# A change to a kernel

A Trainium2 kernel in raw Bass. Each change is traced through the code before it is run; then its result is given, and at the end why.

## The inputs

From the reference program:

~~~python
kernel_name = 'mk_adj_preln_d2_adj_r2_1d5219'
_drawn_inputs = setup_inputs
def setup_inputs(seed: int=0):
    np.random.seed(seed)
    _w = jnp.asarray
    def _rec_inputs():
        import jax
        import jax.numpy as jnp
        _gk = jax.random.key(seed)
        x = -0.0002928 + 1 * jax.random.normal(jax.random.fold_in(_gk, 1), (2048, 256), jnp.float32)
        _a = jax.random.bernoulli(jax.random.fold_in(_gk, 2), 0.0078125, (2048, 2048))
        _a = jnp.logical_or(_a, jnp.swapaxes(_a, -1, -2))
        _a = jnp.logical_or(_a, jnp.eye(2048, dtype=bool))
        _af = _a.astype(jnp.float32)
        _af = _af * jax.random.uniform(jax.random.fold_in(_gk, 3), (2048, 2048), jnp.float32, 0.05, 1000000000.0)
        adj = _af
        return (x, adj)
    x, adj = _rec_inputs()
    def _L0_gnn_setup():
        import jax, jax.numpy as jnp
        import numpy as np
        N_HEADS = 4
        N_HIDDEN = 256
        SLOPE = 0.01
        NEG = -1000000000.0
        key = jax.random.key(seed)
        k1, k2, k3, k4 = jax.random.split(key, 4)
        N, F_IN = (4096, 256)
        h = jax.random.normal(k1, (N, F_IN), dtype=jnp.float32)
        W = jax.random.normal(k2, (F_IN, N_HIDDEN * N_HEADS), dtype=jnp.float32) * 0.05
        a = jax.random.normal(k3, (N_HEADS, 2 * N_HIDDEN, 1), dtype=jnp.float32) * 0.05
        adj_mat = jnp.where(jax.random.uniform(k4, (N, N)) < 0.01, 0.0, NEG).astype(jnp.float32)
        return {'h': h, 'adj_mat': adj_mat, 'W': W, 'a': a}
    _L0_gnn_all = _L0_gnn_setup()
    _L0_gnn_in = {k: v for k, v in _L0_gnn_all.items() if k in ('W', 'a')}
    del _L0_gnn_all
    def _L1_gnn_setup():
        import jax, jax.numpy as jnp
        import numpy as np
        N = 4096
        F_IN = 256
        F_OUT = 256
        DENSITY = 0.01
        key = jax.random.key(seed)
        k_x, k_adj, k_w, k_b = jax.random.split(key, 4)
        input_features = jax.random.normal(k_x, (N, F_IN), dtype=jnp.float32)
        adj = (jax.random.uniform(k_adj, (N, N)) < DENSITY).astype(jnp.float32)
        idx = jnp.arange(N)
        adj = adj.at[idx, idx].set(1.0)
        W = jax.random.normal(k_w, (F_IN, F_OUT), dtype=jnp.float32) / np.sqrt(F_IN)
        b = jax.random.normal(k_b, (F_OUT,), dtype=jnp.float32) * 0.01
        return {'input_features': input_features, 'adj': adj, 'W': W, 'b': b}
    _L1_gnn_all = _L1_gnn_setup()
    _L1_gnn_in = {k: v for k, v in _L1_gnn_all.items() if k in ('W', 'b')}
    del _L1_gnn_all
    return {'x': x, 'adj': adj, 'L0_gnn_W': _L0_gnn_in['W'], 'L0_gnn_a': _L0_gnn_in['a'], 'L1_gnn_W': _L1_gnn_in['W'], 'L1_gnn_b': _L1_gnn_in['b']}
def setup_inputs(seed=0):
    import zlib
    import numpy as np
    out = dict(_drawn_inputs(seed))
    spreads = {}
    factors = {'L1_gnn_b': 6.897}
    for name, (base, spread) in spreads.items():
        noise = np.random.default_rng([zlib.crc32(name.encode()), seed]).standard_normal(out[name].shape)
        drawn = base * np.exp(spread * noise) if base else spread * noise
        out[name] = jnp.asarray(drawn.astype(out[name].dtype))
    for name, factor in factors.items():
        out[name] = (out[name] * factor).astype(out[name].dtype)
    return out
~~~

## The kernel

This version passes the check below. Parts that the changes do not touch are left out, as marked.

~~~python
from contextlib import ExitStack
import concourse.bass as bass
from concourse import mybir
P = 128
N = 2048
F = 256
HEADS = 4
NB = N // P
FK = F // P
UNITS = NB * HEADS
CH = N // 2
CB = CH // P
SLOPE = 0.01
EPS = 1e-5
# ... lines 15 to 25 stand in the diff
    with ctx:
        where = {"": (nc.sbuf_base + 63) // 64 * 64}
        def size(shape, dt):
# ... lines 29 to 35 stand in the diff
            where[""] = at + (size(shape, dt) + 31) // 32 * 32
            assert where[""] <= nc.sbuf_usable_end, name
            return nc.alloc_sbuf_tensor_at(name, shape, dt, offset=at)
        def alias(name, shape, dt, over, skip=0):
            return nc.alloc_sbuf_tensor_at(name, shape, dt, offset=where[over] + skip)
        D = place("dst_rows", [P, HEADS, N], fp32)
        AT = place("mask_t", [P, NB, N], u8)
        H = place("h_split", [P, NB, 2 * F], f32r)
        W = place("w0_split", [P, FK, HEADS, 2 * F], f32r)
# ... lines 45 to 50 stand in the diff
        UT = place("u_t", [P, 2, F], f32r)
        W1 = place("w1", [P, FK, F], fp32)
        B1 = place("b1_rows", [P, F], fp32)
        XR = place("x_res", [P, F], fp32)
        XS = place("x_sum", [P, F], fp32)
        X1 = place("x1", [P, F], fp32)
        HN1 = place("x1_norm", [P, F], fp32)
# ... lines 58 to 63 stand in the diff
        rinv = place("row_inv", [P, HEADS], fp32)
        stat = place("stat", [P, 6], fp32)
        mv = place("mean_var", [P, 2], fp32)
        veps = place("var_eps", [P, 1], fp32)
        rstd = place("rstd", [P, 1], fp32)
        power = place("power", [P, NB], fp32)
        deg = place("deg", [P, NB], fp32)
        rdeg = place("rdeg", [P, NB], fp32)
        XA = alias("x_all", [P, NB, F], fp32, "logits")
        WR = alias("w0_raw", [P, FK, HEADS, F], fp32, "adj_dst")
# ... lines 74 to 96 stand in the diff
        def sem(name):
            return ctx.enter_context(nc.semaphore(name))
        x_in = [sem(f"x_in{g}") for g in range(4)]
        w0_in, a0_in, w1_in, b1_in = sem("w0_in"), sem("a0_in"), sem("w1_in"), sem("b1_in")
# ... lines 101 to 113 stand in the diff
        probs_ready = sem("probs_ready")
        rinv_ready = sem("rinv_ready")
        chunk_transposed = sem("chunk_transposed")
        hi_ready, lo_ready = sem("hi_ready"), sem("lo_ready")
        chunk_multiplied = sem("chunk_multiplied")
# ... lines 119 to 125 stand in the diff
        norm1_ready, h1_transposed, h1_ready, hid_summed, hid_ready = (
            sem("norm1_ready"), sem("h1_transposed"), sem("h1_ready"), sem("hid_summed"),
            sem("hid_ready"))
        hid_hi_ready, hid_lo_ready = sem("hid_hi_ready"), sem("hid_lo_ready")
        cast_ready, out_summed, out_half_ready = sem("cast_ready"), sem("out_summed"), sem("out_half_ready")
# ... lines 131 to 137 stand in the diff
            for ib in range(first):
# ... lines 139 to 142 left out
        def final(ib):
            return isinstance(ib, int) and ib == NB - 1
        block = ctx.enter_context(nc.Block())
        @block.sync
        def _(sp):
            for g in range(4):
                sp.dma_start(XA[:, 4 * g:4 * g + 4, :], blocks(x)[:, 4 * g:4 * g + 4, :]).then_inc(x_in[g], 16)
            sp.dma_start(AB[:, :, :].rearrange("p h d -> p (h d)"), a0.rearrange("h d o -> (h d o)").partition_broadcast(P)).then_inc(a0_in, 16)
            sp.dma_start(WR[:, :, :, :], w0.rearrange("(k p) (h d) -> p k h d", p=P, h=HEADS)).then_inc(w0_in, 16)
# ... lines 152 to 157 stand in the diff
            def store_x1(b):
                sp.wait_ge(x1_ready, b + 1)
# ... lines 160 to 167 stand in the diff
                if not isinstance(ib, int) or ib >= 1:
# ... lines 169 to 181 stand in the diff
                sp.dma_start(out[bass.ds(ib * P, P), :], OUT[:, j, :]).then_inc(out_stored[j], 16)
            with sp.Fori(0, NB // 2) as pair:
                for j in range(2):
                    store(2 * pair + j, j)
            for j in range(2):
                sp.wait_ge(out_stored[j], 8 * NB)
        @block.gpsimd
        def _(pool):
            nc.gpsimd.memset(ident[:, :], 0.0).then_inc(zeroed, 1)
            nc.gpsimd.memset(power[:, :], -0.5).then_inc(power_ready, 1)
# ... lines 192 to 211 stand in the diff
                pool.wait_ge(veps_ready, b + 1)
# ... lines 213 to 253 stand in the diff
                                     bias=src[:, bass.ds(u, 1)]).then_inc(relu_ready, 1)
            def exp(u, h):
                act.wait_ge(logits_ready, u + 1)
                if not isinstance(u, int) or u >= HEADS:
                    act.wait_ge(rinv_ready, u - HEADS + 1)
                nc.scalar.activation(E[:, h % 2, :], E[:, h % 2, :], ACT.Exp, scale=-1.0,
                                     bias=nmax[:, h:h + 1], accum_out=rsum[:, h:h + 1]).then_inc(probs_ready, 1)
# ... lines 261 to 265 left out
            def u_half(v, h):
                act.wait_ge(rinv_ready, v + 1)
                if not isinstance(v, int) or v >= 1:
                    act.wait_ge(u_ready, v)
                act.wait_ge(chunk_multiplied, 2 * v + 2)
                nc.scalar.activation(UH[:, :], ACC[h % 2][:, F:2 * F], ACT.Copy,
                                     scale=rinv[:, h:h + 1]).then_inc(half_ready, 1)
            def ut_high(v):
                if not isinstance(v, int) or v >= 1:
                    act.wait_ge(w_multiplied, v)
                act.wait_ge(u_transposed, v + 1)
                nc.scalar.activation(UT[:, 0, :], PM[:, 0:F], ACT.Copy).then_inc(ut_hi_ready, 1)
            def h1_relu(b):
                if not isinstance(b, int) or b >= 1:
                    act.wait_ge(hid_summed, b)
                act.wait_ge(h1_transposed, b + 1)
                nc.scalar.activation(HT1[:, :, :], PM[:, 0:F].rearrange("p (k c) -> p k c", k=FK),
                                     ACT.Relu).then_inc(h1_ready, 1)
# ... lines 284 to 299 stand in the diff
                    relu_term(u + 3, (h + 3) % 4)
# ... lines 301 to 307 left out
            def body(ib):
# ... lines 309 to 332 stand in the diff
                    act.wait_ge(out_sum_ready, ib - 1)
                act.wait_ge(out_summed, ib + 1)
                if not isinstance(ib, int):
                    act.sem_inc(passed_act, 1)
                nc.scalar.activation(OH[:, j, :], ACC[j][:, F:2 * F], ACT.Copy,
                                     scale=rdeg[:, bass.ds(ib, 1)]).then_inc(out_half_ready, 1)
# ... lines 339 to 342 left out
            with act.Fori(1, NB // 2 - 1) as pair:
                for j in range(2):
                    out_half(2 * pair + j, j)
                    cast(2 * pair + j + 2, j)
            for j in range(2):
                out_half(NB - 2 + j, j)
        @block.tensor
# ... lines 350 to 356 stand in the diff
                    for k in range(FK):
                        c = (b * FK + k) * P
# ... lines 359 to 389 stand in the diff
                    last = nc.tensor.transpose(PP[m][:, j * P:(j + 1) * P], E[:, e, c:c + P], ident[:, :])
                last.then_inc(chunk_transposed, 1)
            def multiply(k, h, c):
                n = (2 * h + c) % 4
                acc = ACC[h % 2]
# ... lines 395 to 403 left out
            def transpose_u(v):
                pe.wait_ge(u_ready, v + 1)
                for k in range(FK):
                    last = nc.tensor.transpose(PM[:, k * P:(k + 1) * P], U[:, k * P:(k + 1) * P], ident[:, :])
                last.then_inc(u_transposed, 1)
# ... lines 409 to 418 left out
            def transpose_h1(b):
                pe.wait_ge(norm1_ready, b + 1)
                for k in range(FK):
                    last = nc.tensor.transpose(PM[:, k * P:(k + 1) * P], HN1[:, k * P:(k + 1) * P], ident[:, :])
                last.then_inc(h1_transposed, 1)
            def hidden(b):
                pe.wait_ge(h1_ready, b + 1)
                for k in range(FK):
                    last = nc.tensor.matmul(PM[:, 0:F], HT1[:, k, :], W1[:, k, :],
                                            start=(k == 0), stop=(k == FK - 1))
                last.then_inc(hid_summed, 1)
            def slot(ib, h):
                u = 4 * ib + h
                m0, m1 = chunk_buffers(h)
                if has(u + 1):
                    pe.wait_ge(probs_ready, u + 2)
                    pe.wait_ge(lo_ready, 2 * u + 2 if h in (0, 3) else 2 * u + 1)
                    transpose_chunk((u + 1, 0), (h + 1) % 2, m0)
# ... lines 437 to 450 stand in the diff
                    elif h == 3:
                        pe.wait_ge(mask_ready, 2 * ib + 3)
                    else:
                        pe.wait_ge(lo_ready, 2 * u + 2)
                    transpose_chunk((u + 1, 1), (h + 1) % 2, m1)
# ... lines 456 to 480 stand in the diff
            def body(ib):
# ... lines 482 to 510 stand in the diff
        @block.vector
        def _(vec):
            chain = [0]
            def link(ins):
# ... lines 515 to 568 stand in the diff
                    vec.sem_inc(passed_vec, 1)
                nc.vector.tensor_tensor_reduce(out=E[:, h % 2, :], in0=E[:, h % 2, :], in1=B[:, h % 2, :],
                                               scale=-1.0, scalar=3.0e38, op0=ALU.add, op1=ALU.min,
                                               accum_out=nmax[:, h:h + 1]).then_inc(logits_ready, 1)
# ... lines 573 to 579 left out
            def u_sum(v, h):
                if not isinstance(v, int) or v >= 1:
                    vec.wait_ge(u_transposed, v)
                vec.wait_ge(half_ready, v + 1)
                nc.vector.scalar_tensor_tensor(U[:, :], ACC[h % 2][:, 0:F], rinv[:, h:h + 1], UH[:, :],
                                               ALU.mult, ALU.add).then_inc(u_ready, 1)
            def ut_low(v):
# ... lines 587 to 596 stand in the diff
                if not isinstance(b, int) or b >= 1:
                    vec.wait_ge(x1_stored, 16 * b)
                nc.vector.tensor_tensor(XS[:, :], PO[:, F:2 * F], XR[:, :], ALU.add).then_inc(x_sum_ready, 1)
                vec.wait_ge(x_sum_ready, b + 1)
                nc.vector.tensor_tensor(X1[:, :], PO[:, 0:F], XS[:, :], ALU.add).then_inc(x1_ready, 1)
# ... lines 602 to 609 left out
            def norm1(b):
                vec.wait_ge(rstd_ready, b + 1)
                if not isinstance(b, int) or b >= 1:
                    vec.wait_ge(h1_transposed, b)
                nc.vector.tensor_scalar(HN1[:, :], X1[:, :], mv[:, 0:1], rstd[:, 0:1], ALU.subtract, ALU.mult)\
                    .then_inc(norm1_ready, 1)
            def hidden(b):
                if not isinstance(b, int) or b >= 1:
                    vec.wait_ge(hid_stored, 16 * b)
                vec.wait_ge(hid_summed, b + 1)
                nc.vector.tensor_tensor(HID[:, :], PM[:, 0:F], B1[:, :], ALU.add).then_inc(hid_ready, 1)
# ... lines 621 to 638 stand in the diff
                    low(2 * u + 3, (2 * h + 3) % 4, m1)
# ... lines 640 to 645 stand in the diff
            low(0, 0, 1)
            low(1, 1, 0)
            mask(0, 1, 1)
            def body(ib):
# ... lines 650 to 660 stand in the diff
                vec.wait_ge(deg_ready, ib + 1)
# ... lines 662 to 676 stand in the diff
                if not isinstance(ib, int) or ib >= 2:
# ... lines 678 to 715 left out
~~~

## The check

Each version is built for the chip and then run in the instruction-level simulator with its race detector on. The run must end, and the outputs must be finite and agree with the reference within bounds. A version can fail by a data race, a semaphore race, a deadlock, NaN or inf, wrong values, a read of memory that it has not written, or a refusal by the build. The simulator fills memory that was never written with NaN and refuses most reads of bytes that still belong to an earlier tile.

## Change 1, to the kernel above

~~~diff
--- before.py
+++ after.py
@@ -15,11 +15,13 @@
 def gnn_kernel(nc, x, adj, w0, a0, w1, b1, out):
     fp32 = mybir.dt.float32
     f32r = mybir.dt.float32r
+    bf16 = mybir.dt.bfloat16
     u8 = mybir.dt.uint8
     ALU = mybir.AluOpType
     ACT = mybir.ActivationFunctionType
     x1_dram = nc.dram_tensor("x1_scratch", (N, F), fp32, kind="Internal").ap()
     hid_dram = nc.dram_tensor("hidden_scratch", (N, F), fp32, kind="Internal").ap()
+    dst_dram = nc.dram_tensor("dst_scratch", (HEADS, NB, P), fp32, kind="Internal").ap()
     def blocks(t):
         return t.rearrange("(b p) f -> p b f", p=P)
     ctx = ExitStack()
@@ -29,7 +31,7 @@
             n = 1
             for s in shape[1:]:
                 n *= s
-            return n * {fp32: 4, f32r: 4, u8: 1}[dt]
+            return n * {fp32: 4, f32r: 4, bf16: 2, u8: 1}[dt]
         def place(name, shape, dt):
             at = where[""]
             where[name] = at
@@ -45,6 +47,7 @@
         E = place("logits", [P, 2, N], fp32)
         B = place("adj_dst", [P, 2, N], fp32)
         ADJ = place("adj_rows", [P, N], fp32)
+        MR = place("mask_rows", [P, N], bf16)
         PT = place("probs_t", [P, 4, 2, CH], f32r)
         U = place("u_rows", [P, F], fp32)
         UH = place("u_half", [P, F], fp32)
@@ -58,6 +61,7 @@
         HT1 = place("h1_t", [P, FK, P], fp32)
         HID = place("hidden", [P, F], fp32)
         ident = place("ident", [P, P], fp32)
+        ident_b = place("ident_b", [P, P], bf16)
         src = place("src_bias", [P, UNITS], fp32)
         nmax = place("neg_max", [P, HEADS], fp32)
         rsum = place("row_sum", [P, HEADS], fp32)
@@ -74,23 +78,32 @@
         AB = alias("a_rows", [P, HEADS, 2 * F], fp32, "adj_dst", 4 * N)
         HT = alias("h_t", [P, FK, N], fp32, "probs_t")
         o = 4 * FK * N
-        WDB = alias("wa_dst_cols", [P, FK, HEADS, P], fp32, "probs_t", o)
-        o += 4 * FK * HEADS * P
         WA = alias("wa", [P, FK, 2, HEADS], fp32, "probs_t", o)
         o += 4 * FK * 2 * HEADS
         JUNK = alias("junk", [P, F], fp32, "probs_t", o)
         o += 4 * F
         ST = alias("x_stats", [P, NB, 6], fp32, "probs_t", o)
         o += 4 * NB * 6
-        LN = alias("ln_terms", [P, 8, NB], fp32, "probs_t", o)
-        HIN = alias("hidden_in", [P, NB, F], fp32, "logits")
-        X1R = alias("x1_in", [P, NB, F], fp32, "adj_dst")
+        MV = alias("x_mean_var", [P, NB, 2], fp32, "probs_t", o)
+        o += 4 * NB * 2
+        VE = alias("x_var_eps", [P, NB], fp32, "probs_t", o)
+        o += 4 * NB
+        RS = alias("x_rstd", [P, NB], fp32, "probs_t", o)
+        o += 4 * NB
+        MB = alias("x_bias", [P, NB], fp32, "probs_t", o)
+        o += 4 * NB
+        DC = alias("dst_cols", [P, NB, HEADS], fp32, "probs_t", o)
+        o += 4 * NB * HEADS
+        DR = alias("dst_block_rows", [NB * HEADS, P], fp32, "probs_t", o)
+        HIN = alias("hidden_in", [P, NB, F], fp32, "adj_dst")
+        X1R = alias("x1_in", [P, NB, F], fp32, "logits")
         OH = alias("out_half", [P, 2, F], fp32, "adj_rows")
         OS = alias("out_sum", [P, 2, F], fp32, "adj_rows", 8 * F)
         OUT = alias("out_rows", [P, 2, F], fp32, "adj_rows", 16 * F)
         def psum(name, cols):
             return ctx.enter_context(nc.psum_tensor(name, [P, cols], fp32))
         PP = [psum(f"ps_chunk{i}", CH) for i in range(2)]
+        PB = [t[:, 0:CH // 2].bitcast(bf16) for t in PP]
         ACC = [psum(f"ps_acc{i}", 2 * F) for i in range(2)]
         PO = psum("ps_out", 2 * F)
         PM = psum("ps_misc", 2 * F)
@@ -101,13 +114,17 @@
         adj_in, xres_in = sem("adj_in"), sem("xres_in")
         x1_stored, hid_stored = sem("x1_stored"), sem("hid_stored")
         hid_in, x1_in, out_stored = sem("hid_in"), sem("x1_in"), [sem("out_stored0"), sem("out_stored1")]
+        dst_stored, dst_in = sem("dst_stored"), [sem(f"dst_in{h}") for h in range(HEADS)]
         zeroed, ident_ready, power_ready = sem("zeroed"), sem("ident_ready"), sem("power_ready")
+        ident_b_ready = sem("ident_b_ready")
         vec_step = sem("vec_step")
-        stats_ready, x_rstd_ready = sem("stats_ready"), sem("x_rstd_ready")
-        norm_ready, h_hi_ready, h_lo_ready = sem("norm_ready"), sem("h_hi_ready"), sem("h_lo_ready")
+        x_var_ready, x_rstd_ready, x_bias_ready = sem("x_var_ready"), sem("x_rstd_ready"), sem("x_bias_ready")
+        h_ready, h_hi_ready, h_lo_ready = sem("h_ready"), sem("h_hi_ready"), sem("h_lo_ready")
         h_transposed, ht_ready = sem("h_transposed"), sem("ht_ready")
-        wa_ready, wdb_ready, w_hi_ready, w_lo_ready = sem("wa_ready"), sem("wdb_ready"), sem("w_hi_ready"), sem("w_lo_ready")
-        src_summed, src_ready, d_summed, d_ready = sem("src_summed"), sem("src_ready"), sem("d_summed"), sem("d_ready")
+        wa_ready, w_hi_ready, w_lo_ready = sem("wa_ready"), sem("w_hi_ready"), sem("w_lo_ready")
+        sd_summed, src_ready, dst_cols_ready = sem("sd_summed"), sem("src_ready"), sem("dst_cols_ready")
+        dst_transposed, dst_rows_ready = sem("dst_transposed"), sem("dst_rows_ready")
+        adj_dst0_ready = sem("adj_dst0_ready")
         adj_dst_ready = sem("adj_dst_ready")
         relu_ready = sem("relu_ready")
         logits_ready = sem("logits_ready")
@@ -119,7 +136,8 @@
         half_ready, u_ready = sem("half_ready"), sem("u_ready")
         u_transposed, ut_hi_ready, ut_lo_ready = sem("u_transposed"), sem("ut_hi_ready"), sem("ut_lo_ready")
         w_multiplied = sem("w_multiplied")
-        adj_transposed, mask_ready = sem("adj_transposed"), sem("mask_ready")
+        mask_rows_ready = sem("mask_rows_ready")
+        mask_transposed, mask_ready = sem("mask_transposed"), sem("mask_ready")
         x_sum_ready, x1_ready, stat_ready, mv_ready, veps_ready, rstd_ready = (
             sem("x_sum_ready"), sem("x1_ready"), sem("stat_ready"), sem("mv_ready"),
             sem("veps_ready"), sem("rstd_ready"))
@@ -131,7 +149,9 @@
         deg_ready, rdeg_ready, out_sum_ready, out_ready = (
             sem("deg_ready"), sem("rdeg_ready"), sem("out_sum_ready"), sem("out_ready"))
         passed_vec, passed_act, passed_pool = sem("passed_vec"), sem("passed_act"), sem("passed_pool")
-        HSPLIT = [(0, 5), (5, 10), (10, 15)]
+        HALF = NB // 2
+        BACK = NB - 2
+        HSPLIT = [(0, HALF), (HALF, BACK)]
         def has(u):
             return not isinstance(u, int) or 0 <= u < UNITS
         def block_loop(eng, body, first=2):
@@ -152,6 +172,13 @@
             sp.dma_start(ADJ[:, :], adj[0:P, :]).then_inc(adj_in, 16)
             sp.dma_start(W1[:, :, :], w1.rearrange("(k p) f -> p k f", p=P)).then_inc(w1_in, 16)
             sp.dma_start(B1[:, :], b1.partition_broadcast(P)).then_inc(b1_in, 16)
+            sp.wait_ge(dst_rows_ready, 1)
+            for h in range(HEADS):
+                sp.dma_start(dst_dram[h, :, :], DR[h * NB:(h + 1) * NB, :]).then_inc(dst_stored, 16)
+            sp.wait_ge(dst_stored, 16 * HEADS)
+            for h in range(HEADS):
+                sp.dma_start(D[:, h, :], dst_dram[h, :, :].rearrange("b p -> (b p)").partition_broadcast(P))\
+                    .then_inc(dst_in[h], 16)
             def store_hidden(b):
                 sp.wait_ge(hid_ready, b + 1)
                 sp.dma_start(hid_dram[bass.ds(b * P, P), :], HID[:, :]).then_inc(hid_stored, 16)
@@ -160,8 +187,8 @@
                 sp.dma_start(x1_dram[bass.ds(b * P, P), :], X1[:, :]).then_inc(x1_stored, 16)
             def body(ib):
                 if not final(ib):
-                    sp.wait_ge(adj_dst_ready, 4 * ib + 4)
-                    sp.wait_ge(adj_transposed, 2 * ib + 2)
+                    sp.wait_ge(adj_dst_ready, 4 * ib + 3)
+                    sp.wait_ge(mask_rows_ready, ib + 1)
                     sp.dma_start(ADJ[:, :], adj[bass.ds((ib + 1) * P, P), :]).then_inc(adj_in, 16)
                 if not isinstance(ib, int) or ib >= 2:
                     store_hidden(ib - 2)
@@ -169,13 +196,12 @@
                     store_x1(ib - 1)
                 sp.dma_start(XR[:, :], x[bass.ds(ib * P, P), :]).then_inc(xres_in, 16)
             block_loop(sp, body)
-            store_hidden(NB - 2)
+            sp.wait_ge(hid_stored, 16 * BACK)
+            sp.wait_ge(logits_ready, UNITS)
+            sp.dma_start(HIN[:, 0:BACK, :], blocks(hid_dram)[:, 0:BACK, :]).then_inc(hid_in, 16)
             store_x1(NB - 1)
-            sp.wait_ge(hid_stored, 16 * (NB - 1))
+            sp.wait_ge(x1_stored, 16 * NB)
             sp.wait_ge(chunk_transposed, 2 * UNITS)
-            sp.dma_start(HIN[:, 0:NB - 1, :], blocks(hid_dram)[:, 0:NB - 1, :]).then_inc(hid_in, 16)
-            sp.wait_ge(x1_stored, 16 * NB)
-            sp.wait_ge(logits_ready, UNITS)
             sp.dma_start(X1R[:, :, :], blocks(x1_dram)).then_inc(x1_in, 16)
             def store(ib, j):
                 sp.wait_ge(out_ready, ib + 1)
@@ -192,20 +218,23 @@
             pool.wait_ge(zeroed, 1)
             nc.gpsimd.affine_select(out=ident[:, :], in_=ident[:, :], compare_op=ALU.not_equal, fill=1.0,
                                     base=0, pattern=[[-1, P]], channel_multiplier=1).then_inc(ident_ready, 1)
+            nc.gpsimd.tensor_copy(ident_b[:, :], ident[:, :]).then_inc(ident_b_ready, 1)
             pool.wait_ge(power_ready, 1)
-            pool.wait_ge(stats_ready, 1)
-            nc.gpsimd.tensor_tensor(LN[:, 7, :], LN[:, 6, :], power[:, :], ALU.pow).then_inc(x_rstd_ready, 1)
+            for g in range(4):
+                c = slice(4 * g, 4 * g + 4)
+                pool.wait_ge(x_var_ready, g + 1)
+                nc.gpsimd.tensor_tensor(RS[:, c], VE[:, c], power[:, c], ALU.pow).then_inc(x_rstd_ready, 1)
             def adj_dst(ib, h):
                 u = 4 * ib + h
                 if h == 0:
                     pool.wait_ge(adj_in, 16 * (ib + 1))
                 if isinstance(u, int) and u < HEADS:
-                    pool.wait_ge(d_ready, 2 * h + 2)
+                    pool.wait_ge(dst_in[h], 16)
                 if not isinstance(u, int) or u >= 2:
                     pool.wait_ge(logits_ready, u - 1)
                     pool.sem_inc(passed_pool, 1)
-                elif u == 0:
-                    pool.wait_ge(w_lo_ready, 1)
+                elif u == 1:
+                    pool.wait_ge(adj_in, 16)
                     pool.wait_ge(wa_ready, 1)
                 nc.gpsimd.tensor_tensor(B[:, h % 2, :], ADJ[:, :], D[:, h, :], ALU.add).then_inc(adj_dst_ready, 1)
             def rstd_of(b):
@@ -213,41 +242,49 @@
                 pool.sem_inc(passed_pool, 1)
                 nc.gpsimd.tensor_tensor(rstd[:, :], veps[:, :], power[:, 0:1], ALU.pow).then_inc(rstd_ready, 1)
             def body(ib):
-                adj_dst(ib, 0)
-                if not isinstance(ib, int) or ib >= 2:
-                    rstd_of(ib - 2)
-                for h in range(1, HEADS):
-                    adj_dst(ib, h)
+                for h in range(HEADS):
+                    if not isinstance(ib, int) or ib + h >= 1:
+                        adj_dst(ib, h)
+                    if h == 1 and (not isinstance(ib, int) or ib >= 2):
+                        rstd_of(ib - 2)
             block_loop(pool, body)
             rstd_of(NB - 2)
             rstd_of(NB - 1)
         @block.scalar
         def _(act):
             for g in range(4):
-                act.wait_ge(norm_ready, 4 * g + 4)
-                nc.scalar.activation(H[:, 4 * g:4 * g + 4, 0:F], XA[:, 4 * g:4 * g + 4, :],
-                                     ACT.Relu).then_inc(h_hi_ready, 1)
+                act.wait_ge(x_bias_ready, g + 1)
+                for b in range(4 * g, 4 * g + 4):
+                    last = nc.scalar.activation(XA[:, b, :], XA[:, b, :], ACT.Relu, scale=RS[:, b:b + 1],
+                                                bias=MB[:, b:b + 1])
+                last.then_inc(h_ready, 1)
             for g in range(4):
                 act.wait_ge(h_transposed, g + 1)
                 nc.scalar.activation(
                     HT[:, :, 4 * g * P:(4 * g + 4) * P].rearrange("p k (b c) -> p b k c", b=4),
                     PP[g % 2][:, :].rearrange("p (b k c) -> p b k c", b=4, k=FK),
-                    ACT.Relu).then_inc(ht_ready, 1)
-            act.wait_ge(src_summed, 1)
-            nc.scalar.activation(src[:, :], PM[:, 0:UNITS], ACT.Copy, scale=-(1.0 - SLOPE)).then_inc(src_ready, 1)
-            for n in range(2 * HEADS):
-                act.wait_ge(d_summed, n + 1)
-                nc.scalar.activation(D[:, n // 2, (n % 2) * CH:(n % 2 + 1) * CH], PP[n % 2][:, :],
-                                     ACT.Copy).then_inc(d_ready, 1)
+                    ACT.Copy).then_inc(ht_ready, 1)
+            for g in range(4):
+                nc.scalar.activation(H[:, 4 * g:4 * g + 4, 0:F], XA[:, 4 * g:4 * g + 4, :],
+                                     ACT.Copy).then_inc(h_hi_ready, 1)
+            act.wait_ge(sd_summed, 1)
+            sd = PM[:, 0:NB * 2 * HEADS].rearrange("p (b s h) -> p b s h", s=2, h=HEADS)
+            nc.scalar.activation(DC[:, :, :].rearrange("p b h -> p h b") if False else DC[:, :, :],
+                                 sd[:, :, 1, :], ACT.Copy).then_inc(dst_cols_ready, 1)
+            nc.scalar.activation(src[:, :].rearrange("p (b h) -> p b h", h=HEADS), sd[:, :, 0, :], ACT.Copy,
+                                 scale=-(1.0 - SLOPE)).then_inc(src_ready, 1)
+            act.wait_ge(dst_transposed, 1)
+            nc.scalar.activation(DR[:, :], ACC[0][0:NB * HEADS, 0:P], ACT.Copy).then_inc(dst_rows_ready, 1)
             def relu_term(u, h):
                 if isinstance(u, int) and u < 2:
                     if u == 0:
                         act.wait_ge(src_ready, 1)
+                        act.wait_ge(h_hi_ready, 4)
                         act.wait_ge(h_lo_ready, 4)
                 else:
                     act.wait_ge(chunk_transposed, 2 * u - 2)
                 if isinstance(u, int) and u < HEADS:
-                    act.wait_ge(d_ready, 2 * u + 2)
+                    act.wait_ge(dst_in[u], 16)
                 if not isinstance(u, int):
                     act.sem_inc(passed_act, 1)
                 nc.scalar.activation(E[:, h % 2, :], D[:, h, :], ACT.Relu, scale=-(1.0 - SLOPE),
@@ -284,16 +321,16 @@
             def slot(ib, h):
                 u = 4 * ib + h
                 m0, m1 = chunk_buffers(h)
-                if h == 3 and (not isinstance(ib, int) or ib >= 1):
-                    h1_relu(ib - 1)
+                if has(u - 2):
+                    ut_high(u - 2)
                 if has(u + 1):
                     high(2 * u + 2, (2 * h + 2) % 4, m0)
-                if has(u - 1):
-                    u_half(u - 1, (h - 1) % 4)
                 if has(u + 2):
                     exp(u + 2, (h + 2) % 4)
                 if has(u - 1):
-                    ut_high(u - 1)
+                    u_half(u - 1, (h - 1) % 4)
+                if h == 3 and (not isinstance(ib, int) or ib >= 1):
+                    h1_relu(ib - 1)
                 if has(u + 1):
                     high(2 * u + 3, (2 * h + 3) % 4, m1)
                 if has(u + 3):
@@ -309,24 +346,32 @@
                 for h in range(HEADS):
                     slot(ib, h)
             block_loop(act, body)
-            u_half(UNITS - 1, 3)
-            ut_high(UNITS - 1)
             def cast(ib, j):
                 if not isinstance(ib, int) or ib >= 2:
                     act.wait_ge(out_summed, ib - 1)
                     act.sem_inc(passed_act, 1)
+                elif isinstance(ib, int):
+                    act.wait_ge(chunk_multiplied, 2 * UNITS - 3 + ib)
                 nc.scalar.activation(PT[:, j, :, :].rearrange("p t (b c) -> p (t b) c", c=P),
                                      AT[:, :, bass.ds(ib * P, P)], ACT.Copy).then_inc(cast_ready, 1)
+            def hidden_high(lo, hi, rows):
+                nc.scalar.activation(H[:, lo:hi, 0:F], rows, ACT.Copy).then_inc(hid_hi_ready, 1)
             act.wait_ge(mask_ready, 2 * NB)
+            cast(0, 0)
+            ut_high(UNITS - 2)
+            act.wait_ge(hid_in, 16)
+            act.wait_ge(chunk_multiplied, 2 * UNITS - 1)
+            hidden_high(*HSPLIT[0], HIN[:, 0:HALF, :])
+            u_half(UNITS - 1, 3)
             act.wait_ge(chunk_multiplied, 2 * UNITS)
-            cast(0, 0)
-            act.wait_ge(hid_in, 16)
-            for lo, hi in HSPLIT:
-                nc.scalar.activation(H[:, lo:hi, 0:F], HIN[:, lo:hi, :], ACT.Copy).then_inc(hid_hi_ready, 1)
+            hidden_high(*HSPLIT[1], HIN[:, HALF:BACK, :])
+            ut_high(UNITS - 1)
             cast(1, 1)
+            act.wait_ge(hid_ready, NB - 1)
+            hidden_high(NB - 2, NB - 1, HID[:, :])
             h1_relu(NB - 1)
             act.wait_ge(hid_ready, NB)
-            nc.scalar.activation(H[:, NB - 1, 0:F], HID[:, :], ACT.Copy).then_inc(hid_hi_ready, 1)
+            hidden_high(NB - 1, NB, HID[:, :])
             def out_half(ib, j):
                 act.wait_ge(rdeg_ready, ib + 1)
                 if not isinstance(ib, int) or ib >= 2:
@@ -350,7 +395,7 @@
         def _(pe):
             pe.wait_ge(ident_ready, 1)
             for g in range(4):
-                pe.wait_ge(norm_ready, 4 * g + 4)
+                pe.wait_ge(h_ready, g + 1)
                 if g >= 2:
                     pe.wait_ge(ht_ready, g - 1)
                 for b in range(4):
@@ -359,31 +404,25 @@
                         last = nc.tensor.transpose(PP[g % 2][:, c:c + P], XA[:, 4 * g + b, k * P:(k + 1) * P],
                                                    ident[:, :])
                 last.then_inc(h_transposed, 1)
-            pe.wait_ge(ht_ready, 4)
             pe.wait_ge(wa_ready, 1)
             for b in range(NB):
+                if b % 4 == 0:
+                    pe.wait_ge(ht_ready, b // 4 + 1)
                 for k in range(FK):
-                    last = nc.tensor.matmul(PM[:, 4 * b:4 * b + 4], HT[:, k, b * P:(b + 1) * P], WA[:, k, 0, :],
+                    c = b * 2 * HEADS
+                    last = nc.tensor.matmul(PM[:, c:c + 2 * HEADS], HT[:, k, b * P:(b + 1) * P], WA[:, k, :, :],
                                             start=(k == 0), stop=(k == FK - 1))
-            last.then_inc(src_summed, 1)
-            pe.wait_ge(wdb_ready, 1)
-            for n in range(2 * HEADS):
-                h, c = n // 2, (n % 2) * CH
-                if n >= 2:
-                    pe.wait_ge(d_ready, n - 1)
-                for q in range(2):
-                    for k in range(FK):
-                        last = nc.tensor.matmul(PP[n % 2][:, q * 512:(q + 1) * 512], WDB[:, k, h, :],
-                                                HT[:, k, c + q * 512:c + (q + 1) * 512],
-                                                start=(k == 0), stop=(k == FK - 1))
-                last.then_inc(d_summed, 1)
-            def adj_chunk(ib, a, m):
+            last.then_inc(sd_summed, 1)
+            pe.wait_ge(dst_cols_ready, 1)
+            nc.tensor.transpose(ACC[0][0:NB * HEADS, 0:P], DC[:, :, :].rearrange("p b h -> p (b h)"),
+                                ident[:, :]).then_inc(dst_transposed, 1)
+            def mask_chunk(ib, a, m):
                 if a == 0:
-                    pe.wait_ge(adj_in, 16 * (ib + 1))
+                    pe.wait_ge(mask_rows_ready, ib + 1)
                 for j in range(CB):
                     c = a * CH + j * P
-                    last = nc.tensor.transpose(PP[m][:, j * P:(j + 1) * P], ADJ[:, c:c + P], ident[:, :])
-                last.then_inc(adj_transposed, 1)
+                    last = nc.tensor.transpose(PB[m][:, j * P:(j + 1) * P], MR[:, c:c + P], ident_b[:, :])
+                last.then_inc(mask_transposed, 1)
             def transpose_chunk(k, e, m):
                 for j in range(CB):
                     c = (k[1]) * CH + j * P
@@ -437,14 +476,14 @@
                 if not isinstance(u, int) or u >= 2:
                     pe.wait_ge(u_ready, u - 1)
                 multiply(2 * u, h, 0)
-                if has(u - 1):
-                    if h == 0 and (not isinstance(ib, int) or ib >= 2):
-                        pe.wait_ge(hid_ready, ib - 1)
-                    elif h == 3 and (not isinstance(ib, int) or ib >= 1):
-                        pe.wait_ge(h1_ready, ib)
-                    elif not isinstance(u, int) or u > 1:
-                        pe.wait_ge(ut_lo_ready, u - 1)
-                    transpose_u(u - 1)
+                if has(u - 2):
+                    if h == 2 and (not isinstance(ib, int) or ib >= 1):
+                        pe.wait_ge(x1_ready, ib)
+                    multiply_w(u - 2, (h - 2) % 4)
+                if h == 3 and (not isinstance(ib, int) or ib >= 1):
+                    transpose_h1(ib - 1)
+                if h == 0 and (not isinstance(ib, int) or ib >= 2):
+                    hidden(ib - 2)
                 if has(u + 1):
                     if h == 0:
                         pe.wait_ge(mask_ready, 2 * ib + 2)
@@ -456,25 +495,21 @@
                 multiply(2 * u + 1, h, 1)
                 if h >= 2 and not final(ib):
                     pe.wait_ge(lo_ready, 2 * u + 3)
-                    adj_chunk(ib + 1, h - 2, h - 2)
+                    mask_chunk(ib + 1, h - 2, h - 2)
                 if has(u - 1):
-                    if h == 1 and (not isinstance(ib, int) or ib >= 1):
-                        pe.wait_ge(x1_ready, ib)
-                    multiply_w(u - 1, (h - 1) % 4)
-                if not isinstance(ib, int) or ib >= 1:
-                    if h == 2:
-                        transpose_h1(ib - 1)
-                    if h == 3:
-                        hidden(ib - 1)
-            pe.wait_ge(d_ready, 2 * HEADS - 1)
-            adj_chunk(0, 0, 0)
-            pe.wait_ge(d_ready, 2 * HEADS)
+                    if h == 3 and (not isinstance(ib, int) or ib >= 1):
+                        pe.wait_ge(h1_ready, ib)
+                    if h == 0 and (not isinstance(ib, int) or ib >= 2):
+                        pe.wait_ge(hid_ready, ib - 1)
+                    transpose_u(u - 1)
+            pe.wait_ge(ident_b_ready, 1)
+            mask_chunk(0, 0, 0)
             pe.wait_ge(probs_ready, 1)
             transpose_chunk((0, 0), 0, 1)
             pe.wait_ge(mask_ready, 1)
             transpose_chunk((0, 1), 0, 0)
             pe.wait_ge(lo_ready, 1)
-            adj_chunk(0, 1, 1)
+            mask_chunk(0, 1, 1)
             pe.wait_ge(w_lo_ready, 1)
             pe.wait_ge(h_lo_ready, 4)
             pe.wait_ge(w1_in, 16)
@@ -482,29 +517,33 @@
                 for h in range(HEADS):
                     slot(ib, h)
             block_loop(pe, body)
+            def aggregate(ib, j, lo=0, hi=NB):
+                if lo == 0:
+                    pe.wait_ge(cast_ready, ib + 1)
+                    if not isinstance(ib, int) or ib >= 2:
+                        pe.wait_ge(out_sum_ready, ib - 1)
+                mask_cols = PT[:, j, :, :].rearrange("p t (b c) -> p (t b) c", c=P)
+                for b in range(lo, hi):
+                    last = nc.tensor.matmul(ACC[j][:, :], mask_cols[:, b, :], H[:, b, :],
+                                            start=(b == 0), stop=(b == NB - 1))
+                if hi == NB:
+                    last.then_inc(out_summed, 1)
+            multiply_w(UNITS - 2, 2)
+            hidden(NB - 2)
             pe.wait_ge(hid_ready, NB - 1)
             transpose_u(UNITS - 1)
+            pe.wait_ge(hid_lo_ready, 1)
+            aggregate(0, 0, 0, HALF)
             multiply_w(UNITS - 1, 3)
+            pe.wait_ge(hid_lo_ready, 2)
+            aggregate(0, 0, HALF, BACK)
             transpose_h1(NB - 1)
+            aggregate(1, 1, 0, HALF)
             hidden(NB - 1)
-            def aggregate(ib, j):
-                pe.wait_ge(cast_ready, ib + 1)
-                if not isinstance(ib, int) or ib >= 2:
-                    pe.wait_ge(out_sum_ready, ib - 1)
-                stat_t = PT[:, j, :, :].rearrange("p t (b c) -> p (t b) c", c=P)
-                for b in range(NB):
-                    if isinstance(ib, int) and ib == 0:
-                        for n, (lo, _) in enumerate(HSPLIT):
-                            if b == lo:
-                                pe.wait_ge(hid_lo_ready, n + 1)
-                        if b == NB - 1:
-                            pe.wait_ge(hid_lo_ready, len(HSPLIT) + 1)
-                    last = nc.tensor.matmul(ACC[j][:, :], stat_t[:, b, :], H[:, b, :],
-                                            start=(b == 0), stop=(b == NB - 1))
-                last.then_inc(out_summed, 1)
-            pe.wait_ge(u_ready, UNITS)
-            aggregate(0, 0)
-            aggregate(1, 1)
+            aggregate(1, 1, HALF, BACK)
+            pe.wait_ge(hid_lo_ready, 4)
+            aggregate(0, 0, BACK, NB)
+            aggregate(1, 1, BACK, NB)
             with pe.Fori(1, NB // 2) as pair:
                 for j in range(2):
                     aggregate(2 * pair + j, j)
@@ -515,54 +554,55 @@
                 chain[0] += 1
                 ins.then_inc(vec_step, 1)
                 vec.wait_ge(vec_step, chain[0])
-            for b in range(NB):
-                if b % 4 == 0:
-                    vec.wait_ge(x_in[b // 4], 16)
-                last = nc.vector.bn_stats(ST[:, b, :], XA[:, b, :])
-            link(last)
-            me, qe, mo, qo = (ST[:, :, i] for i in (1, 2, 4, 5))
-            nc.vector.tensor_tensor(LN[:, 0, :], me, mo, ALU.add)
-            nc.vector.tensor_tensor(LN[:, 2, :], qe, qo, ALU.add)
-            link(nc.vector.tensor_tensor(LN[:, 1, :], me, mo, ALU.subtract))
-            nc.vector.tensor_tensor(LN[:, 3, :], LN[:, 1, :], LN[:, 1, :], ALU.mult)
-            nc.vector.tensor_scalar(LN[:, 5, :], LN[:, 0, :], 0.5, None, ALU.mult)
-            link(nc.vector.tensor_scalar(LN[:, 4, :], LN[:, 2, :], 1.0 / F, EPS, ALU.mult, ALU.add))
-            nc.vector.scalar_tensor_tensor(LN[:, 6, :], LN[:, 3, :], 0.25, LN[:, 4, :], ALU.mult,
-                                           ALU.add).then_inc(stats_ready, 1)
+            for g in range(4):
+                c = slice(4 * g, 4 * g + 4)
+                vec.wait_ge(x_in[g], 16)
+                for b in range(4 * g, 4 * g + 4):
+                    last = nc.vector.bn_stats(ST[:, b, :], XA[:, b, :])
+                link(last)
+                for b in range(4 * g, 4 * g + 4):
+                    last = nc.vector.bn_aggr(MV[:, b, :], ST[:, b, :])
+                link(last)
+                nc.vector.tensor_scalar(VE[:, c], MV[:, c, 1], EPS, None, ALU.add).then_inc(x_var_ready, 1)
+            for g in range(4):
+                c = slice(4 * g, 4 * g + 4)
+                vec.wait_ge(x_rstd_ready, g + 1)
+                nc.vector.scalar_tensor_tensor(MB[:, c], MV[:, c, 0], -1.0, RS[:, c], ALU.mult, ALU.mult)\
+                    .then_inc(x_bias_ready, 1)
             vec.wait_ge(w0_in, 16)
             vec.wait_ge(a0_in, 16)
             for k in range(FK):
                 for s in range(2):
                     for h in range(HEADS):
-                        if k or s or h:
-                            vec.wait_ge(vec_step, chain[0])
-                        ins = nc.vector.tensor_tensor_reduce(
+                        link(nc.vector.tensor_tensor_reduce(
                             out=JUNK[:, :], in0=WR[:, k, h, :], in1=AB[:, h, s * F:(s + 1) * F], scale=1.0,
-                            scalar=0.0, op0=ALU.mult, op1=ALU.add, accum_out=WA[:, k, s, h:h + 1])
-                        chain[0] += 1
-                        ins.then_inc(vec_step, 1)
-            vec.wait_ge(vec_step, chain[0])
+                            scalar=0.0, op0=ALU.mult, op1=ALU.add, accum_out=WA[:, k, s, h:h + 1]))
             vec.sem_inc(wa_ready, 1)
-            vec.wait_ge(x_rstd_ready, 1)
-            for b in range(NB):
-                nc.vector.tensor_scalar(XA[:, b, :], XA[:, b, :], LN[:, 5, b:b + 1], LN[:, 7, b:b + 1],
-                                        ALU.subtract, ALU.mult).then_inc(norm_ready, 1)
-            for k in range(FK):
-                last = nc.vector.tensor_copy(WDB[:, k, :, :], WA[:, k, 1, :].unsqueeze(2).to_broadcast([P, HEADS, P]))
-            last.then_inc(wdb_ready, 1)
             for g in range(4):
                 vec.wait_ge(h_hi_ready, g + 1)
-                nc.vector.scalar_tensor_tensor(H[:, 4 * g:4 * g + 4, F:2 * F], XA[:, 4 * g:4 * g + 4, :], 0.0,
-                                               H[:, 4 * g:4 * g + 4, 0:F], ALU.max, ALU.subtract).then_inc(h_lo_ready, 1)
+                nc.vector.tensor_tensor(H[:, 4 * g:4 * g + 4, F:2 * F], XA[:, 4 * g:4 * g + 4, :],
+                                        H[:, 4 * g:4 * g + 4, 0:F], ALU.subtract).then_inc(h_lo_ready, 1)
             for k in range(FK):
                 link(nc.vector.tensor_scalar(W[:, k, :, 0:F], WR[:, k, :, :], 1.0 / HEADS, None, ALU.mult))
                 last = nc.vector.scalar_tensor_tensor(W[:, k, :, F:2 * F], WR[:, k, :, :], 1.0 / HEADS,
                                                       W[:, k, :, 0:F], ALU.mult, ALU.subtract)
             last.then_inc(w_lo_ready, 1)
             vec.wait_ge(b1_in, 16)
+            def mask_rows(ib):
+                vec.wait_ge(adj_in, 16 * (ib + 1))
+                if not isinstance(ib, int) or ib >= 1:
+                    vec.wait_ge(mask_transposed, 2 * ib)
+                nc.vector.tensor_scalar(MR[:, :], ADJ[:, :], 0.0, None, ALU.not_equal).then_inc(mask_rows_ready, 1)
+            mask_rows(0)
+            vec.wait_ge(w_lo_ready, 1)
+            vec.wait_ge(dst_in[0], 16)
+            nc.vector.tensor_tensor(B[:, 0, :], ADJ[:, :], D[:, 0, :], ALU.add).then_inc(adj_dst0_ready, 1)
             def logits(u, h):
                 vec.wait_ge(relu_ready, u + 1)
-                vec.wait_ge(adj_dst_ready, u + 1)
+                if isinstance(u, int) and u == 0:
+                    vec.wait_ge(adj_dst0_ready, 1)
+                else:
+                    vec.wait_ge(adj_dst_ready, u)
                 if not isinstance(u, int) or u >= HEADS:
                     vec.wait_ge(probs_ready, u - HEADS + 1)
                 if not isinstance(u, int):
@@ -587,10 +627,10 @@
                 vec.wait_ge(ut_hi_ready, v + 1)
                 nc.vector.tensor_tensor(UT[:, 1, :], PM[:, 0:F], UT[:, 0, :], ALU.subtract).then_inc(ut_lo_ready, 1)
             def mask(ib, a, m):
-                vec.wait_ge(adj_transposed, 2 * ib + a + 1)
+                vec.wait_ge(mask_transposed, 2 * ib + a + 1)
                 nc.vector.tensor_scalar(AT[:, a * CB:(a + 1) * CB, bass.ds(ib * P, P)],
-                                        PP[m][:, :].rearrange("p (b c) -> p b c", c=P), 0.0, None,
-                                        ALU.not_equal).then_inc(mask_ready, 1)
+                                        PB[m].rearrange("p (b c) -> p b c", c=P), 1.0, None,
+                                        ALU.mult).then_inc(mask_ready, 1)
             def x1_block(b):
                 vec.wait_ge(xres_in, 16 * (b + 1))
                 vec.wait_ge(w_multiplied, 4 * b + 4)
@@ -621,18 +661,18 @@
             def slot(ib, h):
                 u = 4 * ib + h
                 m0, m1 = chunk_buffers(h)
-                if h == 0 and (not isinstance(ib, int) or ib >= 2):
-                    hidden(ib - 2)
+                if has(u - 2):
+                    ut_low(u - 2)
                 if has(u + 2):
                     logits(u + 2, (h + 2) % 4)
                 if has(u + 1):
                     low(2 * u + 2, (2 * h + 2) % 4, m0)
+                if h == 1 and not final(ib):
+                    mask_rows(ib + 1)
                 if has(u - 1):
                     u_sum(u - 1, (h - 1) % 4)
-                if h == 1 and (not isinstance(ib, int) or ib >= 1):
-                    x1_block(ib - 1)
-                if has(u - 1):
-                    ut_low(u - 1)
+                if h == 0 and (not isinstance(ib, int) or ib >= 2):
+                    hidden(ib - 2)
                 if h == 2 and (not isinstance(ib, int) or ib >= 1):
                     norm1(ib - 1)
                 if has(u + 1):
@@ -640,6 +680,8 @@
                 row_inverse(u, h)
                 if h >= 2 and not final(ib):
                     mask(ib + 1, h - 2, h - 2)
+                if h == 1 and (not isinstance(ib, int) or ib >= 1):
+                    x1_block(ib - 1)
             logits(0, 0)
             mask(0, 0, 0)
             logits(1, 1)
@@ -650,11 +692,6 @@
                 for h in range(HEADS):
                     slot(ib, h)
             block_loop(vec, body, first=3)
-            hidden(NB - 2)
-            u_sum(UNITS - 1, 3)
-            ut_low(UNITS - 1)
-            x1_block(NB - 1)
-            norm1(NB - 1)
             def degree(ib):
                 nc.vector.tensor_reduce(deg[:, bass.ds(ib, 1)], AT[:, bass.ds(ib, 1), :], mybir.AxisListType.XY,
                                         ALU.add).then_inc(deg_ready, 1)
@@ -662,15 +699,22 @@
                 if not isinstance(ib, int):
                     vec.sem_inc(passed_vec, 1)
                 nc.vector.reciprocal(rdeg[:, bass.ds(ib, 1)], deg[:, bass.ds(ib, 1)]).then_inc(rdeg_ready, 1)
+            def hidden_low(n, lo, hi, rows):
+                vec.wait_ge(hid_hi_ready, n)
+                nc.vector.tensor_tensor(H[:, lo:hi, F:2 * F], rows, H[:, lo:hi, 0:F],
+                                        ALU.subtract).then_inc(hid_lo_ready, 1)
+            ut_low(UNITS - 2)
+            hidden(NB - 2)
             vec.wait_ge(hid_in, 16)
-            for n, (lo, hi) in enumerate(HSPLIT):
-                vec.wait_ge(hid_hi_ready, n + 1)
-                nc.vector.tensor_tensor(H[:, lo:hi, F:2 * F], HIN[:, lo:hi, :], H[:, lo:hi, 0:F],
-                                        ALU.subtract).then_inc(hid_lo_ready, 1)
+            hidden_low(1, *HSPLIT[0], HIN[:, 0:HALF, :])
+            u_sum(UNITS - 1, 3)
+            ut_low(UNITS - 1)
+            hidden_low(2, *HSPLIT[1], HIN[:, HALF:BACK, :])
+            x1_block(NB - 1)
+            norm1(NB - 1)
+            hidden_low(3, NB - 2, NB - 1, HID[:, :])
             hidden(NB - 1)
-            vec.wait_ge(hid_hi_ready, len(HSPLIT) + 1)
-            nc.vector.tensor_tensor(H[:, NB - 1, F:2 * F], HID[:, :], H[:, NB - 1, 0:F],
-                                    ALU.subtract).then_inc(hid_lo_ready, 1)
+            hidden_low(4, NB - 1, NB, HID[:, :])
             degree(0)
             vec.wait_ge(x1_in, 16)
             def finish(ib, j):
~~~

### Trace

1. Hunks in diff order:
   - bf16, `dst_dram`, `MR` and `ident_b` are added. `WDB` and `LN` go, and `MV`, `VE`, `RS`, `MB`, `DC` and `DR` are placed in `probs_t`. `HIN` and `X1R` swap regions, and `PB` views `PP` as bf16.
   - Semaphores are renamed and `HSPLIT` becomes (0,8),(8,14).
   - SP: the dst round trip through DRAM, new ADJ reload waits, and a tail without `store_hidden(NB - 2)`.
   - Pool: a copy into `ident_b`, rstd by groups, and unit 0 dropped from `adj_dst`.
   - ScalarE: Relu in place on `XA`, then `DC`, `src` and `DR`, with slots reordered.
   - TensorE: one src/dst matmul per block, bf16 mask transposes, and a split aggregate.
   - VectorE: `bn_aggr`, `mask_rows`, unit 0's B, and a new tail.

2. Alias space in `probs_t` (4*2*1024*4 = 32768 bytes). HT 16384 + WA 64 + JUNK 1024 + ST 384 + MV 128 + VE, RS and MB 192 + DC 256 + DR 512 = 18944. `o` advances after each one except the last, so nothing overlaps. `PB[m]` is 512 fp32 columns, which is 1024 bf16 or 2 KiB, one bank. A bf16 transpose into PSUM keeps its input dtype, and unit-step 128-element runs are even, as the Trainium skill's PSUM page requires.

3. Does unit 0's B overwrite `WR` early? VectorE waits `w_lo_ready` 1 and `dst_in[0]` 16, then writes `B[:, 0, :]`, the 8192 bytes of `WR`. Pool's unit 1 writes the `AB` half after `wa_ready`. `logits(u)` waits `adj_dst_ready` >= u: unit 1 needs 1, unit 63 needs 63, and Pool gives 63 in all. ADJ is reloaded at `4 * ib + 3`. For ib = 0 that means unit 3, which waited `logits_ready` 2, behind `adj_dst0_ready`. Closed.

4. Is dst in the right row order? `DC` is [p, b, h] and is transposed as `"p b h -> p (b h)"`, so row b*4+h holds (b, h). SP sends `DR[h * NB:(h + 1) * NB, :]`, for h = 0 rows 0 to 15, which are blocks 0 to 3 with all four heads. `D[:, h, :]` is therefore scrambled. Does that reach the output? Raw `adj` is added to the logits. Each row has about 33 nonzero entries up to 1e9, with gaps near 1e7, while fp32 there steps by 64. Terms of a few units vanish and the softmax is one-hot. The indexing is wrong, yet these inputs most likely hide it.

5. `ident_b`: who writes `ident` before it is read? Pool runs the memset with `.then_inc(zeroed, 1)`, `pool.wait_ge(zeroed, 1)`, then `affine_select(out=ident ...).then_inc(ident_ready, 1)`. The added next line is `nc.gpsimd.tensor_copy(ident_b[:, :], ident[:, :]).then_inc(ident_b_ready, 1)`. No `pool.wait_ge(ident_ready, 1)` stands between. The next Pool wait, `power_ready`, comes after the copy. The Trainium skill's GPSIMD page states that completion gates only what waits on the semaphore and does not hold back the next Pool instruction. Its stale case concerns partitions written by another core, and here each core reads its own partitions. Program order alone is nevertheless all that links this read to the write, with no completion wait.

6. Does the same kernel order such pairs by semaphore elsewhere? On Pool itself, memset to `affine_select` waits `zeroed`. On VectorE, `XS` to `X1` waits `x_sum_ready`, and `JUNK` rewrites are each chained through `vec_step`. New pairs obey this as well: `ST` to `MV` to `VE` go through `link`, and ScalarE's Relu on `XA` precedes its Copy to H through `h_ready`, TensorE and `h_transposed` 4. The `ident_b` copy is the lone pair without a wait, so a detector that asks for these waits has an unordered write and read of `ident`, 512 bytes per partition, at the very start.

7. First mask consumers: TensorE waits `ident_b_ready` 1 and `mask_rows_ready` 1. `mask_rows(ib + 1)` waits `adj_in` 16*(ib+2) and `mask_transposed` 2*(ib+1), both supplied: slots 2 and 3 of block ib-1 gave the latter. `PP[0]` was drained by `ht_ready` 4. These are sound.

8. Tail: is `HID` counted correctly? SP stores `store_hidden(ib - 2)` for ib = 2 to 15, which is b = 0 to 13, so `hid_stored` ends at 14*16 = 224. The SP wait `16 * BACK` = 224 is met. VectorE's unchanged `hidden(b)` waits `hid_stored` 16*b: b = 14 needs 224, met. The tail then calls `hidden(NB - 1)`, with b = 15, which needs 240. The removed `store_hidden(NB - 2)` was the fifteenth store, and no other line increments `hid_stored`. VectorE stops there for ever. `hid_ready` stays at 15, ScalarE's `wait_ge(hid_ready, NB)` fails to pass, and nothing reaches `out`.

9. Remaining tail: `hidden_high(0..8)` waits `chunk_multiplied` 2*64-1 = 127, past the last reader of H blocks 0 to 7, and blocks 8 to 13 wait 128. `HIN` loads after `logits_ready` 64, when B is free. `X1R` takes `logits` after `chunk_transposed` 128. `cast(0, 0)` and `cast(1, 1)` wait `chunk_multiplied` 125 and 126, covering probability slots 0 and 1. No further conflict appears.

10. Two faults stand. The hang of step 8 is certain if the run gets to the last block. The unordered read of `ident` in step 5 lies in the third compute instruction on Pool, on every schedule, and the semaphore habits of step 6 indicate that the detector wants such a wait. It is met first, so the forecast is a data race, with the hang next should same-engine Pool order be accepted.

Verdict before the run: it fails with a data race (chance of passing: 3 in 100).

### Result

The version failed with a data race.

~~~text
RaceCondition: Single-core race (core 0)
READ(ident_69) without proper synchronization with prior op WRITE(ident_69) which is Pool instruction #8, but this READ is only synchronized with Pool instructions through #5.
Prior Instruction I-230 :  PL TensorScalarAffineSelect out=[dt.float32@ident_69_set:[[128, 128], [1, 128]]] in=[R[Pool_val_1065353216_231], dt.float32@ident_69_set:[[128, 128], [1, 128]]] base=0 pattern=[[-1, 128]] channel_multiplier=1 compare_op=AluOpType.not_equal fill_value=nan  update:S[ident_ready]++1
Current Instruction I-233 :  PL TensorCopy out=[dt.bfloat16@ident_b_70_set:[[128, 128], [1, 128]]] in=[dt.float32@ident_69_set:[[128, 128], [1, 128]]]  update:S[ident_b_ready]++1
~~~

## Trying a fix

Step 5 found it: the TensorCopy into `ident_b` reads `ident`, written by Pool #8, `affine_select`, while synchronised only through #5; waiting for `ident_ready` supplies the order. The patch also mends step 8's hang at `hidden(NB - 1)` and step 4's swapped `DC` order, neither being this slip.

~~~diff
--- before.py
+++ after.py
@@ -93,5 +93,5 @@
         MB = alias("x_bias", [P, NB], fp32, "probs_t", o)
         o += 4 * NB
-        DC = alias("dst_cols", [P, NB, HEADS], fp32, "probs_t", o)
+        DC = alias("dst_cols", [P, HEADS, NB], fp32, "probs_t", o)
         o += 4 * NB * HEADS
         DR = alias("dst_block_rows", [NB * HEADS, P], fp32, "probs_t", o)
@@ -219,4 +219,5 @@
             nc.gpsimd.affine_select(out=ident[:, :], in_=ident[:, :], compare_op=ALU.not_equal, fill=1.0,
                                     base=0, pattern=[[-1, P]], channel_multiplier=1).then_inc(ident_ready, 1)
+            pool.wait_ge(ident_ready, 1)
             nc.gpsimd.tensor_copy(ident_b[:, :], ident[:, :]).then_inc(ident_b_ready, 1)
             pool.wait_ge(power_ready, 1)
@@ -270,5 +271,5 @@
             act.wait_ge(sd_summed, 1)
             sd = PM[:, 0:NB * 2 * HEADS].rearrange("p (b s h) -> p b s h", s=2, h=HEADS)
-            nc.scalar.activation(DC[:, :, :].rearrange("p b h -> p h b") if False else DC[:, :, :],
+            nc.scalar.activation(DC[:, :, :].rearrange("p h b -> p b h"),
                                  sd[:, :, 1, :], ACT.Copy).then_inc(dst_cols_ready, 1)
             nc.scalar.activation(src[:, :].rearrange("p (b h) -> p b h", h=HEADS), sd[:, :, 0, :], ACT.Copy,
@@ -415,5 +416,5 @@
             last.then_inc(sd_summed, 1)
             pe.wait_ge(dst_cols_ready, 1)
-            nc.tensor.transpose(ACC[0][0:NB * HEADS, 0:P], DC[:, :, :].rearrange("p b h -> p (b h)"),
+            nc.tensor.transpose(ACC[0][0:NB * HEADS, 0:P], DC[:, :, :].rearrange("p h b -> p (h b)"),
                                 ident[:, :]).then_inc(dst_transposed, 1)
             def mask_chunk(ib, a, m):
@@ -655,5 +656,7 @@
                     .then_inc(norm1_ready, 1)
             def hidden(b):
-                if not isinstance(b, int) or b >= 1:
+                if isinstance(b, int) and b == NB - 1:
+                    vec.wait_ge(hid_lo_ready, 3)
+                elif not isinstance(b, int) or b >= 1:
                     vec.wait_ge(hid_stored, 16 * b)
                 vec.wait_ge(hid_summed, b + 1)
~~~

The copy now follows completion of `affine_select`. `hidden(15)` waits for `hid_lo_ready` 3, behind both readers of block 14 in `HID`, instead of an unreachable 240. Row h*16+b of `DR` now matches the slices that SP stores, with the same 256 bytes for `DC`. The main risks are an unlisted race in the reordered slots or tail, since the first run stopped very early, and the strided `DC` write; the recounted waits make passing likely. Chance of passing: 80 in 100.

The patched version passed the check.

The pass confirms that the `ident` race is gone and the tail ends; the patched version was not run on a chip. The new `ident_ready` wait cures the race and gives up only an overlap between two Pool instructions. The `hid_lo_ready` and `DC` hunks were never run alone, so neither the hang nor the hiding of scrambled rows by these inputs is shown. The row order could also be mended in SP's stores from `DR`.

## Why change 1 failed

The deciding rule comes from the message: program order on Pool does not synchronise a read with an earlier Pool write. Before the change no Pool instruction copied `ident`, and its TensorE reader waited `ident_ready`.

Harm on a chip is unclear. The GPSIMD page's measured stale read concerns partitions that a different core wrote. Here both operands start at partition 0, so each core reads what it wrote itself.

The trace in hindsight. Step 5 decided it.

Step 10 is false in "the third compute instruction on Pool": two memsets and `affine_select` precede the copy, so it is the fourth. Step 1 is false in "one src/dst matmul per block": the loop over `k` issues two per block, since `FK` is 2, and each serves the src and dst columns together.

Step 8's hang recounts, but no run showed it, since the race stopped the first run and the patched version no longer waits for 240.

Step 4's scrambled rows recount as well. Its "gaps near 1e7" is low: about 33 entries spread up to 1e9 lie about 3e7 apart on average, which leaves its argument standing. That the inputs hide the wrong order is a guess, not run.

Step 9 rests partly on the left-out body of `multiply`.

The result settles the doubt in step 10: the check does not accept same-engine Pool order for this pair.

To carry over. When a change adds a Pool instruction that reads what an earlier Pool instruction writes, check that a wait or an explicit drain between the two covers the producer's completion, a wait directly or through a chain of waits; a wait that covers only instructions before the producer, or one placed after the read, does not order the pair.
